# A change to a kernel

A Trainium2 kernel in raw Bass. Each change is traced through the code before it is run; then its result is given, and at the end why.

## The inputs

From the reference program:

~~~python
kernel_name = 'mk_adaln_d1_jaxref_r8_f3fc06'
~~~

The reference program's inputs, by name, type and shape:

~~~text
L0_attn_x: float32 [8, 512, 128]
L0_attn_norm_w: float32 [128]
L0_attn_W_v: float32 [128, 128]
L0_attn_W_a: float32 [2176, 128]
L0_attn_W_out: float32 [128, 128]
L0_ffn_router_weight: float32 [8, 128]
L0_ffn_router_bias: float32 [8]
L0_ffn_gate_up_proj: float32 [8, 512, 128]
L0_ffn_gate_up_proj_bias: float32 [8, 512]
L0_ffn_down_proj: float32 [8, 128, 256]
L0_ffn_down_proj_bias: float32 [8, 128]
L0_c: float32 [8, 128]
L0_wmod: float32 [128, 768]
~~~

## The kernel

This version passes the check below. Parts that the changes do not touch are left out, as marked.

~~~python
from contextlib import ExitStack
import concourse.bass as bass
from concourse import mybir
F32 = mybir.dt.float32
ALU = mybir.AluOpType
ACT = mybir.ActivationFunctionType
AX_X = mybir.AxisListType.X
P = 128
EPS = 1e-5
ALPHA = 1.702
LIMIT = 7.0
TOP_K = 4
FLOOR = 0.25
SILU_LIMIT = 11.914 / (1.0 + 2.718281828459045 ** -11.914)
class Event:
    def __init__(self, sem, per):
        self.sem, self.per = sem, per
    def at(self, c, n):
        return c * self.per + n
def is_first(c):
    return isinstance(c, int) and c == 0
def adaln_block(nc, x, norm_w, w_v, w_a, w_out, router_w, router_b, gu_w, gu_b, down_w, down_b, cond, w_mod, out):
    B, T, D = x.shape
    E, I2, _ = gu_w.shape
    I = I2 // 2
    KI = I // P
    HI = D
    M = w_a.shape[0] // D - 1
    H = D // M
    M1 = M + 1
    NG = HI * M1
    NL = NG + D
    TS = P // B
    TILES = 2
    CS = TILES * TS
    NC = T // CS
    N = TILES * P
    ROW = M * M1
    BH = B * H
    LC = 512
    KL = -(-NL // LC)
# ... lines 42 to 47 left out
    with ExitStack() as ctx:
        def sb(name, shape):
            return ctx.enter_context(nc.sbuf_tensor(name, shape, F32))
        def sem(name):
            return ctx.enter_context(nc.semaphore(name))
        def event(name, per):
            return Event(sem(name), per)
# ... lines 55 to 69 left out
        wgu = sb("wgu", [P, E, I2])
        wd = sb("wd", [P, E, KI, D])
        wo = sb("wo", [P, D])
        rw = sb("rw", [P, E])
        bgu = sb("bgu", [P, E, 2 * KI])
        bd = sb("bd", [E, D])
        rb = sb("rb", [P, E])
        mod = sb("mod", [P, 6, D])
        g_abs = sb("g_abs", [P, D])
        ident = sb("ident", [P, P])
        lower = sb("lower", [P, E, E])
        minus_half = sb("minus_half", [P, 1])
        eps_mean = sb("eps_mean", [P, 1])
        eps_sum = sb("eps_sum", [P, 1])
        xg = sb("xg", [P, TILES, D])
        st1 = sb("st1", [P, TILES, 6])
        mv1 = sb("mv1", [P, TILES, 2])
        ve1 = sb("ve1", [P, TILES, 1])
        rs1 = sb("rs1", [P, TILES, 1])
        xh = sb("xh", [P, TILES, D])
        hh = sb("hh", [P, TILES, D])
        res = sb("res", [P, TILES, D])
        sq_junk = sb("sq_junk", [P, TILES, D])
        ms = sb("ms", [P, TILES, 1])
        me = sb("me", [P, TILES, 1])
        rms = sb("rms", [P, TILES, 1])
        ht = sb("ht", [P, N])
        lg = sb("lg", [P, TILES, NG])
        vv = sb("vv", [P, TILES, HI])
        nmax = sb("nmax", [P, TILES, HI])
# ... lines 100 to 106 stand in the diff
        yt_tok = sb("yt_tok", [P, TILES, HI])
        yt = sb("yt", [P, N])
        r_in = sb("r_in", [P, TILES, D])
        go = sb("go", [P, TILES, D])
        xn = sb("xn", [P, TILES, D])
        st2 = sb("st2", [P, TILES, 6])
        mv2 = sb("mv2", [P, TILES, 2])
        ve2 = sb("ve2", [P, TILES, 1])
        rs2 = sb("rs2", [P, TILES, 1])
# ... lines 116 to 137 stand in the diff
        yacc = sb("yacc", [P, TILES, D])
# ... lines 139 to 147 stand in the diff
            return ps[:, 7, j * P:(j + 1) * P]
        in_c, in_wmod, in_nw, in_wa = sem("in_c"), sem("in_wmod"), sem("in_nw"), sem("in_wa")
# ... lines 150 to 157 left out
        x_in = [event(f"x_in{j}", 16) for j in range(TILES)]
        st1_ok, mv1_ok = event("st1_ok", TILES), event("mv1_ok", TILES)
        ve1_ok, rs1_ok = event("ve1_ok", 1), event("rs1_ok", 1)
        xh_ok, hm_ok, h_ok = event("xh_ok", TILES), event("hm_ok", 1), event("h_ok", 1)
        gh_ok, res_ok = event("gh_ok", 1), event("res_ok", 1)
        res_st = [event(f"res_st{j}", 16) for j in range(TILES)]
        ms_ok, me_ok, rms_ok = event("ms_ok", TILES), event("me_ok", 1), event("rms_ok", 1)
        ht_ps, ht_ok = event("ht_ps", 1), event("ht_ok", 1)
        lg_ps, lg_ev = event("lg_ps", TILES * KL), event("lg_ev", TILES * KL)
# ... lines 167 to 169 left out
        zs_ok, rz_ok, rv_ok = event("zs_ok", TILES * H), event("rz_ok", TILES), event("rv_ok", TILES)
# ... lines 171 to 173 left out
        scan = event("scan", STEP_INCS * CS)
# ... lines 175 to 178 left out
        r_ld = [event(f"r_ld{j}", 16) for j in range(TILES)]
        go_ok, xn_ok = event("go_ok", TILES), event("xn_ok", 1)
# ... lines 181 to 192 stand in the diff
        gu_done = event("gu_done", 2 * E)
        sg_ok, up_ok = event("sg_ok", E), event("up_ok", E)
        clamp_ok = event("clamp_ok", E)
        act_ok = event("act_ok", KI * E)
        dn_done = event("dn_done", E)
        weighted_ok, acc_ok = event("weighted_ok", E), event("acc_ok", E)
        gy_ok, ro_ok = event("gy_ok", 1), event("ro_ok", 1)
        out_st = [event(f"out_st{j}", 16) for j in range(TILES)]
        block = ctx.enter_context(nc.Block())
        DEPTH = 7
# ... lines 203 to 213 stand in the diff
        N_GROUPS = N_WA + E + E * KI // 4 + 1
        def wl_dst(j0, n):
            v = wl[:, 0:NG].rearrange("p (r j) -> p j r", j=M1)
            return v[:, j0:j0 + n, :]
        def wl_src(bank, n):
            return ps[:, bank, 0:n * P].rearrange("p (j r) -> p j r", j=n)
        @block.sync
        def _(sp):
# ... lines 222 to 231 left out
            def run(a, g, e, s, p, m, o):
# ... lines 233 to 303 left out
        def _(pool):
# ... lines 305 to 314 left out
            def both(row):
                return mod[:, row, :].unsqueeze(1).broadcast_to([P, TILES, D])
            def inv_sqrt(src, eps, mid, dst, mid_ok, dst_ok, c):
                nc.gpsimd.tensor_tensor(mid[:, :, 0], src, eps[:, :].broadcast_to([P, TILES]), ALU.add
                                        ).then_inc(mid_ok.sem, 1)
# ... lines 320 to 333 stand in the diff
                pool.wait_ge(nmax_ok.sem, nmax_ok.at(g, H * j + H // 2 * (part + 1)))
                v = lg[:, j, :].rearrange("p (r k) -> p r k", k=M1)[:, lo:hi, :]
                nc.gpsimd.tensor_tensor(v, v, nmax[:, j, lo:hi].unsqueeze(2).broadcast_to([P, HI // 2, M1]),
                                        ALU.add).then_inc(sub_ok.sem, 1)
            def first_h(a):
                if is_first(a):
                    pool.wait_ge(mod_ready, 1)
                else:
                    pool.wait_ge(ht_ps.sem, ht_ps.at(a - 1, 1))
                pool.wait_ge(xh_ok.sem, xh_ok.at(a, TILES))
                nc.gpsimd.tensor_tensor(hh[:, :, :], xh[:, :, :], both(1), ALU.mult).then_inc(hm_ok.sem, 1)
                pool.wait_ge(hm_ok.sem, hm_ok.at(a, 1))
                nc.gpsimd.tensor_tensor(hh[:, :, :], hh[:, :, :], both(0), ALU.add).then_inc(h_ok.sem, 1)
            def residual(a):
# ... lines 348 to 353 stand in the diff
            def new_residual(p):
                pool.wait_ge(go_ok.sem, go_ok.at(p, TILES))
                if not is_first(p):
                    pool.wait_ge(xm_ld.sem, xm_ld.at(p, 0))
                for j in range(TILES):
                    pool.wait_ge(r_ld[j].sem, r_ld[j].at(p, 16))
                nc.gpsimd.tensor_tensor(xn[:, :, :], go[:, :, :], r_in[:, :, :], ALU.add).then_inc(xn_ok.sem, 1)
            def second_h(p):
                pool.wait_ge(xh2_ok.sem, xh2_ok.at(p, TILES))
                nc.gpsimd.tensor_tensor(h2[:, :, :], xh2[:, :, :], both(4), ALU.mult).then_inc(hm2_ok.sem, 1)
                pool.wait_ge(hm2_ok.sem, hm2_ok.at(p, 1))
                nc.gpsimd.tensor_tensor(h2[:, :, :], h2[:, :, :], both(3), ALU.add).then_inc(h2_ok.sem, 1)
            def accumulate(m, k):
                pool.wait_ge(weighted_ok.sem, weighted_ok.at(m, k + 1))
                if k == 0:
                    pool.wait_ge(bias_ok.sem, bias_ok.at(m, 1))
                else:
# ... lines 371 to 426 stand in the diff
            act.wait_ge(in_c, 16)
            nc.scalar.activation(c_tmp[:, 0, :], c_rows[:, :], ACT.Exp, scale=-1.0).then_inc(c_step, 1)
            for k in range(6):
                act.wait_ge(mod_ps, 2)
                src = ps[:, 6 + k // 4, (k % 4) * P:(k % 4 + 1) * P]
                if k in (1, 4):
                    nc.scalar.activation(mod[:, k, :], src, ACT.Copy, bias=1.0).then_inc(mod_step, 1)
# ... lines 434 to 441 left out
            for n in range(1, N_GROUPS):
# ... lines 443 to 446 left out
                if n < N_WA:
                    last = nc.scalar.activation(wl_dst(*WA_GROUPS[n - 1]), wl_src(bank, 4), ACT.Copy,
                                                scale=nws[:, 0:1])
# ... lines 450 to 464 left out
            def logits_out(g, n):
# ... lines 466 to 472 left out
                if k < KL - 1:
                    nc.scalar.activation(lg[:, j, k * LC:(k + 1) * LC], ps[:, bank, :], ACT.Copy,
                                         scale=rms[:, j, :]).then_inc(lg_ev.sem, 1)
                else:
                    w = NG - k * LC
                    nc.scalar.activation(lg[:, j, k * LC:NG], ps[:, bank, 0:w], ACT.Copy, scale=rms[:, j, :])
                    if not is_first(g):
# ... lines 480 to 500 stand in the diff
                if k >= 2:
                    act.wait_ge(acc_ok.sem, acc_ok.at(m, k - 1))
# ... lines 503 to 517 stand in the diff
                    if g is not None and k < KL:
                        logits_out(g, 2 * k)
                    if m is not None:
                        if k == 1:
                            act.wait_ge(b_ps.sem, b_ps.at(m, 1))
                            if not is_first(m):
                                act.wait_ge(gy_ok.sem, gy_ok.at(m - 1, 1))
                            nc.scalar.activation(yacc[:, :, :].rearrange("p j d -> p (j d)"), ps[:, 6, 0:N],
                                                 ACT.Copy).then_inc(bias_ok.sem, 1)
                        if k >= 1:
                            weigh_expert(m, k - 1)
                    if g is not None and k < KL:
                        logits_out(g, 2 * k + 1)
                    if k == 2 and p is not None:
                        act.wait_ge(yt_ps.sem, yt_ps.at(p, 1))
                        nc.scalar.activation(yt[:, :], ps[:, 6, 0:N], ACT.Copy).then_inc(yt_ok.sem, 1)
                    if k == 3 and a is not None:
                        act.wait_ge(h_ok.sem, h_ok.at(a, 1))
                        for j in range(TILES):
                            nc.scalar.activation(sq_junk[:, j, :], hh[:, j, :], ACT.Square,
                                                 accum_out=ms[:, j, :]).then_inc(ms_ok.sem, 1)
                    if k == 5 and a is not None:
                        act.wait_ge(ht_ps.sem, ht_ps.at(a, 1))
# ... lines 541 to 553 stand in the diff
        def _(dve):
            dve.wait_ge(c_step, 1)
            nc.vector.tensor_scalar(c_tmp[:, 1, :], c_tmp[:, 0, :], 1.0, None, ALU.add).then_inc(c_step, 1)
# ... lines 557 to 559 left out
            nc.vector.tensor_tensor(c_rows[:, :], c_rows[:, :], c_tmp[:, 2, :], ALU.mult).then_inc(c_step, 1)
# ... lines 561 to 609 left out
            def normalise(dst, src, mv, rs, rs_ok, dst_ok, c, j):
                dve.wait_ge(rs_ok.sem, rs_ok.at(c, 1))
                nc.vector.tensor_scalar(dst[:, j, :], src[:, j, :], mv[:, j, 0:1], rs[:, j, :],
                                        ALU.subtract, ALU.mult).then_inc(dst_ok.sem, 1)
            def row_max(g, j, h):
                done = -(-(h + 1) * M * M1 // LC)
                dve.wait_ge(lg_ev.sem, lg_ev.at(g, KL * j + done))
                nc.vector.tensor_reduce(nmax[:, j, h * M:(h + 1) * M],
                                        lg[:, j, h * M * M1:(h + 1) * M * M1].rearrange("p (r k) -> p r k", k=M1),
                                        AX_X, ALU.max, negate=True).then_inc(nmax_ok.sem, 1)
            def row_sum(e, j, h):
                if h == 0:
                    dve.wait_ge(exp_ok.sem, exp_ok.at(e, j + 1))
                nc.vector.tensor_reduce(zs[:, j, h * M:(h + 1) * M],
                                        ex[:, j, h * M * M1:(h + 1) * M * M1].rearrange("p (r k) -> p r k", k=M1),
                                        AX_X, ALU.add).then_inc(zs_ok.sem, 1)
            def row_inverse(e, j):
                dve.wait_ge(zs_ok.sem, zs_ok.at(e, H * (j + 1)))
# ... lines 628 to 636 stand in the diff
                    dve.wait_ge(g_ld[j].sem, g_ld[j].at(s, 16))
                if not (is_first(s) and t == 0):
                    dve.wait_ge(scan.sem, scan.at(s, STEP_INCS * t))
                nc.vector.tensor_tensor(
                    prod[:, :].rearrange("p (i k) -> p i k", k=M1),
                    gates[:, t, :].rearrange("p (i k) -> p i k", k=M1),
                    state[:, (t - 1) % TS, :].unsqueeze(1).broadcast_to([BH, M, M1]), ALU.mult).then_inc(scan.sem, 1)
            def scan_sums(s, t):
                dve.wait_ge(scan.sem, scan.at(s, STEP_INCS * t + 1))
                nc.vector.tensor_reduce(state[:, t % TS, 1:M1], prod[:, :].rearrange("p (i k) -> p i k", k=M1),
                                        AX_X, ALU.add).then_inc(scan.sem, 1)
            def scan_out(s, j):
                if not is_first(s):
                    dve.wait_ge(y_st[j].sem, y_st[j].at(s, 0))
# ... lines 651 to 703 stand in the diff
                nc.vector.tensor_scalar(up[:, k % 2, :], up[:, k % 2, :], 1.0 + LIMIT, 1.0 - LIMIT,
                                        ALU.min, ALU.max).then_inc(clamp_ok.sem, 1)
            def hidden(m, k, q):
                if q == 0:
                    dve.wait_ge(sg_ok.sem, sg_ok.at(m, k + 1))
                    dve.wait_ge(clamp_ok.sem, clamp_ok.at(m, k + 1))
                    if k >= 2:
                        dve.wait_ge(dn_done.sem, dn_done.at(m, k - 1))
# ... lines 712 to 799 stand in the diff
            pe.wait_ge(consts, CONSTS)
            pe.wait_ge(c_step, 4)
            nc.tensor.transpose(ps[:, 5, 0:B], c_rows[:, :], ident[0:B, 0:B]).then_inc(c_t, 1)
            pe.wait_ge(c_step, 5)
            pe.wait_ge(in_wmod, 16)
            nc.tensor.matmul(ps[:, 6, :], c_tok[:, :], wmod_sb[:, 0:512], start=True, stop=True).then_inc(mod_ps, 1)
# ... lines 806 to 845 left out
            def logits(g, n):
# ... lines 847 to 849 left out
                if n >= 2:
                    pe.wait_ge(lg_ev.sem, lg_ev.at(g, n - 1))
                elif not is_first(g):
                    pe.wait_ge(lg_ev.sem, lg_ev.at(g - 1, TILES * KL + n - 1))
                w = min(LC, NL - k * LC)
                nc.tensor.matmul(ps[:, n % 2, 0:w], ht[:, j * P:(j + 1) * P], wl[:, k * LC:k * LC + w], start=True,
                                 stop=True).then_inc(lg_ps.sem, 1)
            def gate_up(m, k):
# ... lines 858 to 873 stand in the diff
                pe.wait_ge(act_ok.sem, act_ok.at(m, KI * (k + 1)))
                if k >= 1:
                    pe.wait_ge(weighted_ok.sem, weighted_ok.at(m, k))
                elif not is_first(m):
                    pe.wait_ge(weighted_ok.sem, weighted_ok.at(m - 1, E))
# ... lines 879 to 883 left out
            def run(a, g, e, s, p, m, o):
                for k in range(E):
                    if m is not None:
                        gate_up(m, k)
                    if g is not None and k < KL:
                        logits(g, 2 * k)
# ... lines 890 to 896 stand in the diff
                        for j in range(TILES):
                            last = nc.tensor.matmul(bank_a(j), combt[:, j * P:(j + 1) * P], bd[:, :], start=True, stop=True)
# ... lines 899 to 901 left out
                    if g is not None and k < KL:
# ... lines 903 to 926 left out
                    if p is not None and k == 6:
# ... lines 928 to 931 left out
                        pe.wait_ge(h2_ok.sem, h2_ok.at(p, 1))
                        for j in range(TILES):
# ... lines 934 to 942 stand in the diff
                    down(m, E - 1)
            whole(pe, run)
# ... lines 945 to 966 left out
~~~

## The check

Each version is built for the chip and then run in the instruction-level simulator with its race detector on. The run must end, and the outputs must be finite and agree with the reference within bounds. A version can fail by a data race, a semaphore race, a deadlock, NaN or inf, wrong values, a read of memory that it has not written, or a refusal by the build. The simulator fills memory that was never written with NaN and refuses most reads of bytes that still belong to an earlier tile. The race detector takes semaphore waits and drains, with what follows from them, as order. Queue order serves between TensorE's matmuls and transposes, except in the row-tile case below; on another engine it does not order a compute instruction's write after an earlier compute instruction's read, whatever the distance. It also counts as data races, when nothing orders them, two engines on one PSUM bank and 32-partition quadrant, reads included; two matmuls from different row tiles of one tiling mode into one bank and quadrant; and two Pool instructions in which different Q7 cores both read or both write the same 16 partitions, the cores being counted from each operand's start partition. A wait on an engine's compute instruction covers its earlier compute instructions. Most reads of SBUF or PSUM bytes last written under another tensor's name are refused, padding included.

## Change 1, to the kernel above

~~~diff
--- before.py
+++ after.py
@@ -100,7 +100,6 @@
         ex = sb("ex", [P, TILES, NG])
         zs = sb("zs", [P, TILES, HI])
         rz = sb("rz", [P, TILES, HI])
-        rv = sb("rv", [P, TILES, HI])
         gates = sb("gates", [BH, CS, ROW])
         ys = sb("ys", [BH, TILES, TS, M])
         prod = sb("prod", [BH, ROW])
@@ -116,22 +115,16 @@
         xm = sb("xm", [P, TILES, D])
         xh2 = sb("xh2", [P, TILES, D])
         h2 = sb("h2", [P, TILES, D])
-        h2t_next = sb("h2t_next", [P, N])
-        h2t = sb("h2t", [P, N])
+        h2t = sb("h2t", [P, 2, N])
         rl = sb("rl", [P, TILES, E])
         rmx = sb("rmx", [P, TILES])
         rgt = sb("rgt", [P, TILES, E, E])
-        req = sb("req", [P, TILES, E, E])
-        rank = sb("rank", [P, TILES, E])
-        chosen = sb("chosen", [P, TILES, E])
         rdl = sb("rdl", [P, TILES, E])
         rex = sb("rex", [P, TILES, E])
-        rsl = sb("rsl", [P, TILES, E])
         rsum = sb("rsum", [P, TILES])
         rrec = sb("rrec", [P, TILES])
-        comb = sb("comb", [P, TILES, E])
+        comb = sb("comb", [P, 2, TILES, E])
         combt = sb("combt", [E, N])
-        sg = sb("sg", [P, 2, KI * N])
         up = sb("up", [P, 2, KI * N])
         act_t = sb("act_t", [P, 2, KI * N])
         weighted = sb("weighted", [P, 2, TILES, D])
@@ -139,9 +132,14 @@
         gy = sb("gy", [P, TILES, D])
         res_out = sb("res_out", [P, TILES, D])
         ps = ctx.enter_context(nc.psum_tensor("ps", [P, 8, 512], F32))
-        def gu_ps(e, which):
-            return ps[:, 2 + (2 * e + which) % 3, :]
+        def gu_ps(m, k, which):
+            return ps[:, 2 + (2 * (m * E + k) + which) % 3, :]
         state = ps[0:BH, 5, 0:TS * M1].rearrange("p (t k) -> p t k", k=M1)
+        free = TS * M1
+        rl_ps = ps[:, 5, free:free + TILES * E].rearrange("p (j e) -> p j e", j=TILES)
+        rank = ps[:, 5, free + TILES * E:free + 2 * TILES * E].rearrange("p (j e) -> p j e", j=TILES)
+        rsl = ps[:, 5, free + 2 * TILES * E:free + 3 * TILES * E].rearrange("p (j e) -> p j e", j=TILES)
+        req = ps[:, 5, free + 3 * TILES * E:free + (3 + E) * TILES * E].rearrange("p (j e f) -> p j e f", j=TILES, e=E)
         def bank_a(j):
             return ps[:, 6, j * P:(j + 1) * P]
         def dn_ps(j):
@@ -181,12 +179,11 @@
         st2_ok, mv2_ok = event("st2_ok", TILES), event("mv2_ok", TILES)
         ve2_ok, rs2_ok = event("ve2_ok", 1), event("rs2_ok", 1)
         xh2_ok, hm2_ok, h2_ok = event("xh2_ok", TILES), event("hm2_ok", 1), event("h2_ok", 1)
-        h2t_ps, h2t_next_ok = event("h2t_ps", 1), event("h2t_next_ok", 1)
+        h2t_ps, h2t_ok = event("h2t_ps", 1), event("h2t_ok", 1)
         r_ps = event("r_ps", 1)
-        rank_in = event("rank_in", 7)
+        rank_in = event("rank_in", 8)
         rex_ok = event("rex_ok", 1)
         xm_ld = event("xm_ld", 16)
-        h2t_ok = event("h2t_ok", 1)
         weigh = event("weigh", 5)
         combt_ps, combt_ok, b_ps = event("combt_ps", 1), event("combt_ok", 1), event("b_ps", 1)
         bias_ok = event("bias_ok", 1)
@@ -203,11 +200,7 @@
         def whole(eng, run):
             def peeled(it):
                 run(*[it - d if 0 <= it - d < NC else None for d in range(DEPTH)])
-            for it in range(DEPTH):
-                peeled(it)
-            with eng.Fori(DEPTH, NC) as it:
-                run(*[it - d for d in range(DEPTH)])
-            for it in range(NC, NC + DEPTH - 1):
+            for it in range(NC + DEPTH - 1):
                 peeled(it)
         WA_GROUPS = [(1, 4), (5, 4), (9, 4), (13, 4)]
         N_WA = 1 + len(WA_GROUPS)
@@ -320,14 +313,17 @@
                 pool.wait_ge(mid_ok.sem, mid_ok.at(c, 1))
                 nc.gpsimd.tensor_tensor(dst[:, :, 0], mid[:, :, 0], minus_half[:, :].broadcast_to([P, TILES]), ALU.pow
                                         ).then_inc(dst_ok.sem, 1)
+            def gate_value(e, j):
+                pool.wait_ge(zs_ok.sem, zs_ok.at(e, H * (j + 1)))
+                v = ex[:, j, :].rearrange("p (r k) -> p r k", k=M1)
+                nc.gpsimd.tensor_tensor(v[:, :, 0], v[:, :, 0], vv[:, j, :], ALU.mult).then_inc(rv_ok.sem, 1)
             def norm_gates(e, j, part):
                 if part == 0:
+                    pool.wait_ge(rz_ok.sem, rz_ok.at(e, j + 1))
                     pool.wait_ge(rv_ok.sem, rv_ok.at(e, j + 1))
                 lo, hi = part * HI // 2, (part + 1) * HI // 2
                 v = ex[:, j, :].rearrange("p (r k) -> p r k", k=M1)[:, lo:hi, :]
-                nc.gpsimd.tensor_tensor(v[:, :, 0], v[:, :, 0], rv[:, j, lo:hi], ALU.mult)
-                nc.gpsimd.tensor_tensor(v[:, :, 1:M1], v[:, :, 1:M1],
-                                        rz[:, j, lo:hi].unsqueeze(2).broadcast_to([P, HI // 2, M]),
+                nc.gpsimd.tensor_tensor(v, v, rz[:, j, lo:hi].unsqueeze(2).broadcast_to([P, HI // 2, M1]),
                                         ALU.mult).then_inc(norm_ok.sem, 1)
             def sub_max(g, j, part):
                 lo, hi = part * HI // 2, (part + 1) * HI // 2
@@ -348,6 +344,7 @@
                 if not is_first(a):
                     for j in range(TILES):
                         pool.wait_ge(res_st[j].sem, res_st[j].at(a, 0))
+                pool.wait_ge(h_ok.sem, h_ok.at(a, 1))
                 nc.gpsimd.tensor_tensor(res[:, :, :], hh[:, :, :], both(2), ALU.mult).then_inc(gh_ok.sem, 1)
                 pool.wait_ge(gh_ok.sem, gh_ok.at(a, 1))
                 nc.gpsimd.tensor_tensor(res[:, :, :], res[:, :, :], xg[:, :, :], ALU.add).then_inc(res_ok.sem, 1)
@@ -371,56 +368,66 @@
                     pool.wait_ge(acc_ok.sem, acc_ok.at(m, k))
                 nc.gpsimd.tensor_tensor(yacc[:, :, :], yacc[:, :, :], weighted[:, k % 2, :, :], ALU.add
                                         ).then_inc(acc_ok.sem, 1)
+            def finish(o):
+                accumulate(o, E - 1)
+                pool.wait_ge(acc_ok.sem, acc_ok.at(o, E))
+                nc.gpsimd.tensor_tensor(gy[:, :, :], yacc[:, :, :], both(5), ALU.mult).then_inc(gy_ok.sem, 1)
+                if not is_first(o):
+                    for j in range(TILES):
+                        pool.wait_ge(out_st[j].sem, out_st[j].at(o, 0))
+                pool.wait_ge(xm_ld.sem, xm_ld.at(o, 16))
+                pool.wait_ge(gy_ok.sem, gy_ok.at(o, 1))
+                nc.gpsimd.tensor_tensor(res_out[:, :, :], gy[:, :, :], xm[:, :, :], ALU.add).then_inc(ro_ok.sem, 1)
             def run(a, g, e, s, p, m, o):
-                for k in range(E):
-                    if m is not None and k >= 1:
-                        accumulate(m, k - 1)
-                    if k == 2 and a is not None:
-                        pool.wait_ge(mv1_ok.sem, mv1_ok.at(a, TILES))
-                        inv_sqrt(mv1[:, :, 1], eps_mean, ve1, rs1, ve1_ok, rs1_ok, a)
-                    if e is not None:
-                        if k == 2:
-                            norm_gates(e, 0, 0)
-                            norm_gates(e, 0, 1)
-                        if k == 4:
-                            norm_gates(e, 1, 0)
-                            norm_gates(e, 1, 1)
-                    if k == 3 and a is not None:
-                        first_h(a)
-                    if k == 4 and p is not None:
-                        new_residual(p)
-                    if k == 5:
-                        if p is not None:
-                            pool.wait_ge(mv2_ok.sem, mv2_ok.at(p, TILES))
-                            inv_sqrt(mv2[:, :, 1], eps_mean, ve2, rs2, ve2_ok, rs2_ok, p)
-                        if a is not None:
-                            pool.wait_ge(ms_ok.sem, ms_ok.at(a, TILES))
-                            if g is not None:
-                                pool.wait_ge(lg_ev.sem, lg_ev.at(g, TILES * KL))
-                            inv_sqrt(ms[:, :, 0], eps_sum, me, rms, me_ok, rms_ok, a)
-                        if g is not None:
-                            sub_max(g, 0, 0)
-                    if k == 6:
-                        if p is not None:
-                            second_h(p)
-                        if g is not None:
-                            sub_max(g, 0, 1)
-                        if a is not None:
-                            residual(a)
-                    if k == 7 and g is not None:
-                        sub_max(g, 1, 0)
+                if a is not None:
+                    pool.wait_ge(mv1_ok.sem, mv1_ok.at(a, TILES))
+                    inv_sqrt(mv1[:, :, 1], eps_mean, ve1, rs1, ve1_ok, rs1_ok, a)
+                    first_h(a)
+                if o is not None:
+                    finish(o)
+                if e is not None:
+                    gate_value(e, 0)
+                    norm_gates(e, 0, 0)
+                    norm_gates(e, 0, 1)
+                    gate_value(e, 1)
+                if m is not None:
+                    accumulate(m, 0)
+                if e is not None:
+                    norm_gates(e, 1, 0)
+                    norm_gates(e, 1, 1)
+                if m is not None:
+                    accumulate(m, 1)
+                if a is not None:
+                    residual(a)
+                if g is not None:
+                    sub_max(g, 0, 0)
+                if p is not None:
+                    new_residual(p)
+                if m is not None:
+                    accumulate(m, 2)
+                if g is not None:
+                    sub_max(g, 0, 1)
+                if p is not None:
+                    pool.wait_ge(mv2_ok.sem, mv2_ok.at(p, TILES))
+                    inv_sqrt(mv2[:, :, 1], eps_mean, ve2, rs2, ve2_ok, rs2_ok, p)
+                if m is not None:
+                    accumulate(m, 3)
+                if g is not None:
+                    sub_max(g, 1, 0)
+                if p is not None:
+                    second_h(p)
+                if a is not None:
+                    pool.wait_ge(ms_ok.sem, ms_ok.at(a, TILES))
+                    if g is not None:
+                        pool.wait_ge(lg_ev.sem, lg_ev.at(g, TILES * KL))
+                    inv_sqrt(ms[:, :, 0], eps_sum, me, rms, me_ok, rms_ok, a)
+                if m is not None:
+                    accumulate(m, 4)
                 if g is not None:
                     sub_max(g, 1, 1)
                 if m is not None:
-                    accumulate(m, E - 1)
-                    pool.wait_ge(acc_ok.sem, acc_ok.at(m, E))
-                    nc.gpsimd.tensor_tensor(gy[:, :, :], yacc[:, :, :], both(5), ALU.mult).then_inc(gy_ok.sem, 1)
-                    if not is_first(m):
-                        for j in range(TILES):
-                            pool.wait_ge(out_st[j].sem, out_st[j].at(m, 0))
-                    pool.wait_ge(xm_ld.sem, xm_ld.at(m, 16))
-                    pool.wait_ge(gy_ok.sem, gy_ok.at(m, 1))
-                    nc.gpsimd.tensor_tensor(res_out[:, :, :], gy[:, :, :], xm[:, :, :], ALU.add).then_inc(ro_ok.sem, 1)
+                    accumulate(m, 5)
+                    accumulate(m, 6)
             whole(pool, run)
         @block.scalar
         def _(act):
@@ -480,21 +487,21 @@
                         act.wait_ge(rv_ok.sem, rv_ok.at(g - 1, j + 1))
                     nc.scalar.activation(vv[:, j, :], ps[:, bank, w:w + D], ACT.Copy,
                                          scale=rms[:, j, :]).then_inc(lg_ev.sem, 1)
-            def silu_and_up(m, k):
+            def up_and_silu(m, k):
                 act.wait_ge(gu_done.sem, gu_done.at(m, 2 * k + 1))
                 if k >= 2:
                     act.wait_ge(act_ok.sem, act_ok.at(m, KI * (k - 1)))
                 elif not is_first(m):
                     act.wait_ge(act_ok.sem, act_ok.at(m - 1, KI * (E + k - 1)))
                 for q in range(KI):
-                    last = nc.scalar.activation(sg[:, k % 2, q * N:(q + 1) * N], gu_ps(k, 0)[:, q * N:(q + 1) * N],
-                                                ACT.Silu, bias=bgu[:, k, q:q + 1], scale=ALPHA)
-                last.then_inc(sg_ok.sem, 1)
+                    last = nc.scalar.activation(up[:, k % 2, q * N:(q + 1) * N], gu_ps(m, k, 0)[:, q * N:(q + 1) * N],
+                                                ACT.Identity, bias=bgu[:, k, KI + q:KI + q + 1])
+                last.then_inc(up_ok.sem, 1)
                 act.wait_ge(gu_done.sem, gu_done.at(m, 2 * k + 2))
                 for q in range(KI):
-                    last = nc.scalar.activation(up[:, k % 2, q * N:(q + 1) * N], gu_ps(k, 1)[:, q * N:(q + 1) * N],
-                                                ACT.Identity, bias=bgu[:, k, KI + q:KI + q + 1])
-                last.then_inc(up_ok.sem, 1)
+                    cols = gu_ps(m, k, 1)[:, q * N:(q + 1) * N]
+                    last = nc.scalar.activation(cols, cols, ACT.Silu, bias=bgu[:, k, q:q + 1], scale=ALPHA)
+                last.then_inc(sg_ok.sem, 1)
             def weigh_expert(m, k):
                 act.wait_ge(dn_done.sem, dn_done.at(m, k + 1))
                 act.wait_ge(weigh.sem, weigh.at(m, 5))
@@ -503,15 +510,17 @@
                 elif not is_first(m):
                     act.wait_ge(acc_ok.sem, acc_ok.at(m - 1, E + k - 1))
                 for j in range(TILES):
-                    last = nc.scalar.activation(weighted[:, k % 2, j, :], dn_ps(j), ACT.Copy, scale=comb[:, j, k:k + 1])
+                    last = nc.scalar.activation(weighted[:, k % 2, j, :], dn_ps(j), ACT.Copy, scale=comb[:, m % 2, j, k:k + 1])
                 last.then_inc(weighted_ok.sem, 1)
             def run(a, g, e, s, p, m, o):
                 if e is not None:
                     for j in range(TILES):
                         softmax_exp(e, j)
+                if o is not None:
+                    weigh_expert(o, E - 1)
                 for k in range(E):
                     if m is not None:
-                        silu_and_up(m, k)
+                        up_and_silu(m, k)
                         if k == 1:
                             act.wait_ge(combt_ps.sem, combt_ps.at(m, 1))
                             nc.scalar.activation(combt[:, :], ps[0:E, 6, 0:N], ACT.Copy).then_inc(combt_ok.sem, 1)
@@ -541,13 +550,11 @@
                         nc.scalar.activation(ht[:, :], ps[:, 6, 0:N], ACT.Copy).then_inc(ht_ok.sem, 1)
                     if k == 6 and p is not None:
                         act.wait_ge(h2t_ps.sem, h2t_ps.at(p, 1))
-                        if m is not None:
-                            act.wait_ge(h2t_ok.sem, h2t_ok.at(m, 1))
-                        nc.scalar.activation(h2t_next[:, :], ps[:, 6, 0:N], ACT.Copy).then_inc(h2t_next_ok.sem, 1)
-                if m is not None:
-                    weigh_expert(m, E - 1)
+                        if p >= 2:
+                            act.wait_ge(gu_done.sem, gu_done.at(p - 2, 2 * E))
+                        nc.scalar.activation(h2t[:, p % 2, :], ps[:, 6, 0:N], ACT.Copy).then_inc(h2t_ok.sem, 1)
                 if p is not None:
-                    act.wait_ge(rank_in.sem, rank_in.at(p, 7))
+                    act.wait_ge(rank_in.sem, rank_in.at(p, 5))
                     nc.scalar.activation(rex[:, :, :], rdl[:, :, :], ACT.Exp).then_inc(rex_ok.sem, 1)
             whole(act, run)
         @block.vector
@@ -628,9 +635,6 @@
                 if not is_first(e):
                     dve.wait_ge(norm_ok.sem, norm_ok.at(e - 1, 2 * j + 2))
                 nc.vector.reciprocal(rz[:, j, :], zs[:, j, :]).then_inc(rz_ok.sem, 1)
-            def row_value(e, j):
-                dve.wait_ge(rz_ok.sem, rz_ok.at(e, j + 1))
-                nc.vector.tensor_tensor(rv[:, j, :], rz[:, j, :], vv[:, j, :], ALU.mult).then_inc(rv_ok.sem, 1)
             def scan_products(s, t):
                 if t % TS == 0:
                     j = t // TS
@@ -651,53 +655,52 @@
                 dve.wait_ge(scan.sem, scan.at(s, STEP_INCS * TS * (j + 1)))
                 nc.vector.tensor_copy(ys[:, j, :, :], state[0:BH, :, 1:M1]).then_inc(ys_ok.sem, 1)
             def router_ranks(p, n):
-                other = rl[:, :, :].unsqueeze(2).broadcast_to([P, TILES, E, E])
+                other = rl_ps.unsqueeze(2).broadcast_to([P, TILES, E, E])
                 own = rl[:, :, :].unsqueeze(3).broadcast_to([P, TILES, E, E])
                 if n == 0:
                     dve.wait_ge(r_ps.sem, r_ps.at(p, 1))
-                    nc.vector.tensor_tensor(rl[:, :, :],
-                                            ps[:, 6, 0:N].rearrange("p (j c) -> p j c", j=TILES)[:, :, 0:E],
-                                            rb[:, :].unsqueeze(1).broadcast_to([P, TILES, E]), ALU.add
-                                            ).then_inc(rank_in.sem, 1)
+                    logit = ps[:, 6, 0:N].rearrange("p (j c) -> p j c", j=TILES)[:, :, 0:E]
+                    bias = rb[:, :].unsqueeze(1).broadcast_to([P, TILES, E])
+                    nc.vector.tensor_tensor(rl[:, :, :], logit, bias, ALU.add).then_inc(rank_in.sem, 1)
+                    nc.vector.tensor_tensor(rl_ps, logit, bias, ALU.add).then_inc(rank_in.sem, 1)
                 elif n == 1:
-                    dve.wait_ge(rank_in.sem, rank_in.at(p, 1))
-                    nc.vector.tensor_reduce(rmx[:, :], rl[:, :, :], AX_X, ALU.max).then_inc(rank_in.sem, 1)
-                    nc.vector.tensor_tensor(req[:, :, :, :], other, own, ALU.is_equal).then_inc(rank_in.sem, 1)
+                    dve.wait_ge(rank_in.sem, rank_in.at(p, 2))
+                    nc.vector.tensor_reduce(rmx[:, :], rl_ps, AX_X, ALU.max).then_inc(rank_in.sem, 1)
+                    nc.vector.tensor_tensor(req, other, own, ALU.is_equal).then_inc(rank_in.sem, 1)
                 elif n == 2:
-                    dve.wait_ge(rank_in.sem, rank_in.at(p, 3))
-                    nc.vector.tensor_tensor(rdl[:, :, :], rl[:, :, :], rmx[:, :].unsqueeze(2).broadcast_to([P, TILES, E]),
+                    dve.wait_ge(rank_in.sem, rank_in.at(p, 4))
+                    nc.vector.tensor_tensor(rdl[:, :, :], rl_ps, rmx[:, :].unsqueeze(2).broadcast_to([P, TILES, E]),
                                             ALU.subtract).then_inc(rank_in.sem, 1)
-                    nc.vector.tensor_tensor(req[:, :, :, :], req[:, :, :, :],
-                                            lower[:, :, :].unsqueeze(1).broadcast_to([P, TILES, E, E]), ALU.mult
+                    nc.vector.tensor_tensor(req, req, lower[:, :, :].unsqueeze(1).broadcast_to([P, TILES, E, E]), ALU.mult
                                             ).then_inc(rank_in.sem, 1)
                 elif n == 3:
                     nc.vector.tensor_tensor(rgt[:, :, :, :], other, own, ALU.is_gt).then_inc(rank_in.sem, 1)
                 else:
-                    dve.wait_ge(rank_in.sem, rank_in.at(p, 6))
-                    nc.vector.tensor_tensor(rgt[:, :, :, :], rgt[:, :, :, :], req[:, :, :, :], ALU.add
-                                            ).then_inc(rank_in.sem, 1)
+                    dve.wait_ge(rank_in.sem, rank_in.at(p, 7))
+                    nc.vector.tensor_tensor(rgt[:, :, :, :], rgt[:, :, :, :], req, ALU.add).then_inc(rank_in.sem, 1)
             def combine_weights(m, n):
                 if n == 0:
-                    dve.wait_ge(rank_in.sem, rank_in.at(m, 7))
-                    nc.vector.tensor_reduce(rank[:, :, :], rgt[:, :, :, :], AX_X, ALU.add).then_inc(weigh.sem, 1)
+                    dve.wait_ge(rank_in.sem, rank_in.at(m, 8))
+                    nc.vector.tensor_reduce(rank, rgt[:, :, :, :], AX_X, ALU.add).then_inc(weigh.sem, 1)
                 elif n == 1:
                     dve.wait_ge(weigh.sem, weigh.at(m, 1))
                     dve.wait_ge(rex_ok.sem, rex_ok.at(m, 1))
-                    nc.vector.scalar_tensor_tensor(out=rsl[:, :, :].rearrange("p j e -> p (j e)"),
-                                                   in0=rank[:, :, :].rearrange("p j e -> p (j e)"), scalar=TOP_K - 0.5,
+                    nc.vector.scalar_tensor_tensor(out=rsl.rearrange("p j e -> p (j e)"),
+                                                   in0=rank.rearrange("p j e -> p (j e)"), scalar=TOP_K - 0.5,
                                                    in1=rex[:, :, :].rearrange("p j e -> p (j e)"), op0=ALU.is_lt,
                                                    op1=ALU.mult).then_inc(weigh.sem, 1)
                 elif n == 2:
                     dve.wait_ge(weigh.sem, weigh.at(m, 2))
-                    nc.vector.tensor_reduce(rsum[:, :], rsl[:, :, :], AX_X, ALU.add).then_inc(weigh.sem, 1)
+                    nc.vector.tensor_reduce(rsum[:, :], rsl, AX_X, ALU.add).then_inc(weigh.sem, 1)
                 elif n == 3:
                     dve.wait_ge(weigh.sem, weigh.at(m, 3))
                     nc.vector.reciprocal(rrec[:, :], rsum[:, :]).then_inc(weigh.sem, 1)
                 else:
                     dve.wait_ge(weigh.sem, weigh.at(m, 4))
-                    if not is_first(m):
-                        dve.wait_ge(weighted_ok.sem, weighted_ok.at(m - 1, E))
-                    nc.vector.tensor_tensor(comb[:, :, :], rsl[:, :, :], rrec[:, :].unsqueeze(2).broadcast_to([P, TILES, E]),
+                    if m >= 2:
+                        dve.wait_ge(weighted_ok.sem, weighted_ok.at(m - 2, E))
+                    nc.vector.tensor_tensor(comb[:, m % 2, :, :], rsl,
+                                            rrec[:, :].unsqueeze(2).broadcast_to([P, TILES, E]),
                                             ALU.mult).then_inc(weigh.sem, 1)
             def clamp_up(m, k):
                 dve.wait_ge(up_ok.sem, up_ok.at(m, k + 1))
@@ -712,88 +715,74 @@
                     elif not is_first(m):
                         dve.wait_ge(dn_done.sem, dn_done.at(m - 1, E + k - 1))
                 cols = slice(q * N, (q + 1) * N)
-                nc.vector.scalar_tensor_tensor(out=act_t[:, k % 2, cols], in0=sg[:, k % 2, cols], scalar=SILU_LIMIT,
+                nc.vector.scalar_tensor_tensor(out=act_t[:, k % 2, cols], in0=gu_ps(m, k, 1)[:, cols], scalar=SILU_LIMIT,
                                                in1=up[:, k % 2, cols], op0=ALU.min, op1=ALU.mult).then_inc(act_ok.sem, 1)
             def aggregate(st, mv, st_ok, mv_ok, c, j):
                 dve.wait_ge(st_ok.sem, st_ok.at(c, j + 1))
                 dve.sem_inc(passed_dve, 1)
                 nc.vector.bn_aggr(mv[:, j, :], st[:, j, :]).then_inc(mv_ok.sem, 1)
-            def between(k, n, a, g, e, p, m):
+            def between(u, a, g, e, p, m):
                 if m is not None:
-                    if n == 3:
-                        clamp_up(m, k)
-                    if n == 5:
-                        hidden(m, k, 0)
-                    if n == 6:
-                        hidden(m, k, 1)
+                    if u in (10, 12, 14, 16, 18):
+                        combine_weights(m, (u - 10) // 2)
+                    if u >= 22 and u < 22 + 9 * E:
+                        k, r = (u - 22) // 9, (u - 22) % 9
+                        if r == 0:
+                            clamp_up(m, k)
+                        if r in (3, 4):
+                            hidden(m, k, r - 3)
                 if e is not None:
-                    if k == 0 and n in (8, 9, 10, 11):
-                        row_sum(e, 0, n - 8)
-                    if k == 1 and n in (0, 1, 2, 4):
-                        row_sum(e, 0, 4 + min(n, 3))
-                    if k == 1 and n == 9:
+                    if 9 <= u < 17:
+                        row_sum(e, 0, u - 9)
+                    if u == 18:
                         row_inverse(e, 0)
-                    if k == 1 and n == 11:
-                        row_value(e, 0)
-                    if k == 2 and n in (0, 1, 2, 4, 7, 8, 9, 10):
-                        row_sum(e, 1, (0, 1, 2, 4, 7, 8, 9, 10).index(n))
-                    if k == 3 and n == 0:
+                    if 19 <= u < 27:
+                        row_sum(e, 1, u - 19)
+                    if u == 28:
                         row_inverse(e, 1)
-                    if k == 3 and n == 2:
-                        row_value(e, 1)
                 if g is not None:
-                    if k == 3 and n in (4, 7, 8, 9):
-                        row_max(g, 0, (4, 7, 8, 9).index(n))
-                    if k == 4 and n in (0, 1, 2, 4):
-                        row_max(g, 0, 4 + (0, 1, 2, 4).index(n))
-                    if k == 5 and n in (4, 9, 10, 11):
-                        row_max(g, 1, (4, 9, 10, 11).index(n))
-                    if k == 6 and n in (0, 1, 2, 4):
-                        row_max(g, 1, 4 + (0, 1, 2, 4).index(n))
+                    if 33 <= u < 49 and u % 2:
+                        row_max(g, 0, (u - 33) // 2)
+                    if 53 <= u < 69 and u % 2:
+                        row_max(g, 1, (u - 53) // 2)
                 if a is not None:
-                    if k == 1 and n in (7, 8):
-                        dve.wait_ge(x_in[n - 7].sem, x_in[n - 7].at(a, 16))
-                        nc.vector.bn_stats(st1[:, n - 7, :], xg[:, n - 7, :]).then_inc(st1_ok.sem, 1)
-                    if k == 1 and n == 10:
+                    if u in (1, 2):
+                        dve.wait_ge(x_in[u - 1].sem, x_in[u - 1].at(a, 16))
+                        nc.vector.bn_stats(st1[:, u - 1, :], xg[:, u - 1, :]).then_inc(st1_ok.sem, 1)
+                    if u == 4:
                         for j in range(TILES):
                             aggregate(st1, mv1, st1_ok, mv1_ok, a, j)
-                    if k == 2 and n == 11:
+                    if u == 8:
                         for j in range(TILES):
                             normalise(xh, xg, mv1, rs1, rs1_ok, xh_ok, a, j)
                 if p is not None:
-                    if k == 3 and n in (10, 11):
+                    if u in (44, 46):
+                        j = (u - 44) // 2
                         dve.wait_ge(o_ps.sem, o_ps.at(p, 1))
-                        nc.vector.tensor_tensor(go[:, n - 10, :], bank_a(n - 10), mod[:, 2, :], ALU.mult
+                        nc.vector.tensor_tensor(go[:, j, :], bank_a(j), mod[:, 2, :], ALU.mult
                                                 ).then_inc(go_ok.sem, 1)
-                    if k == 4 and n in (9, 10):
+                    if u in (54, 56):
+                        j = (u - 54) // 2
                         dve.wait_ge(xn_ok.sem, xn_ok.at(p, 1))
-                        nc.vector.bn_stats(st2[:, n - 9, :], xn[:, n - 9, :]).then_inc(st2_ok.sem, 1)
-                    if k == 5 and n == 0:
+                        nc.vector.bn_stats(st2[:, j, :], xn[:, j, :]).then_inc(st2_ok.sem, 1)
+                    if u == 58:
                         for j in range(TILES):
                             aggregate(st2, mv2, st2_ok, mv2_ok, p, j)
-                    if k == 5 and n in (7, 8):
-                        normalise(xh2, xn, mv2, rs2, rs2_ok, xh2_ok, p, n - 7)
-                    if k == 7 and n in (4, 7, 8, 9, 10):
-                        router_ranks(p, (4, 7, 8, 9, 10).index(n))
-                if m is not None and k == 0 and n in (0, 1, 2, 4, 7):
-                    combine_weights(m, (0, 1, 2, 4, 7).index(n))
+                    if u in (68, 69):
+                        normalise(xh2, xn, mv2, rs2, rs2_ok, xh2_ok, p, u - 68)
+                    if u in (86, 87, 90, 92, 93):
+                        router_ranks(p, (86, 87, 90, 92, 93).index(u))
             def run(a, g, e, s, p, m, o):
                 for t in range(CS):
-                    k, n = t // (CS // E), 3 * (t % (CS // E))
                     if s is not None:
                         scan_products(s, t)
-                    between(k, n, a, g, e, p, m)
+                    between(3 * t, a, g, e, p, m)
                     if s is not None:
                         scan_sums(s, t)
                         if t % TS == TS - 1:
                             scan_out(s, t // TS)
-                    between(k, n + 1, a, g, e, p, m)
-                    between(k, n + 2, a, g, e, p, m)
-                if p is not None:
-                    dve.wait_ge(h2t_next_ok.sem, h2t_next_ok.at(p, 1))
-                    if m is not None:
-                        dve.wait_ge(gu_done.sem, gu_done.at(m, 2 * E))
-                    nc.vector.tensor_copy(h2t[:, :], h2t_next[:, :]).then_inc(h2t_ok.sem, 1)
+                    between(3 * t + 1, a, g, e, p, m)
+                    between(3 * t + 2, a, g, e, p, m)
             whole(dve, run)
         @block.tensor
         def _(pe):
@@ -858,16 +847,14 @@
                 if k == 0:
                     pe.wait_ge(h2t_ok.sem, h2t_ok.at(m, 1))
                 for which in range(2):
-                    if which == 0 and k >= 2:
-                        pe.wait_ge(up_ok.sem, up_ok.at(m, k - 1))
-                    elif which == 1 and k >= 1:
-                        pe.wait_ge(sg_ok.sem, sg_ok.at(m, k))
-                    elif not is_first(m):
-                        pe.wait_ge(sg_ok.sem, sg_ok.at(m - 1, E))
-                        pe.wait_ge(up_ok.sem, up_ok.at(m - 1, E))
+                    if which == 0 and m * E + k >= 2:
+                        pe.wait_ge(act_ok.sem, act_ok.at(m, KI * (k - 1)))
+                    elif which == 1 and m * E + k >= 1:
+                        pe.wait_ge(up_ok.sem, up_ok.at(m, k))
+                    rows = (1 - which) * I
                     for q in range(KI):
-                        last = nc.tensor.matmul(gu_ps(k, which)[:, q * N:(q + 1) * N],
-                                                wgu[:, k, which * I + q * P:which * I + (q + 1) * P], h2t[:, :],
+                        last = nc.tensor.matmul(gu_ps(m, k, which)[:, q * N:(q + 1) * N],
+                                                wgu[:, k, rows + q * P:rows + (q + 1) * P], h2t[:, m % 2, :],
                                                 start=True, stop=True)
                     last.then_inc(gu_done.sem, 1)
             def down(m, k):
@@ -890,7 +877,7 @@
                     if m is not None and k == 1:
                         pe.wait_ge(weigh.sem, weigh.at(m, 5))
                         for j in range(TILES):
-                            last = nc.tensor.transpose(bank_a(j)[0:E, :], comb[:, j, :], ident[:, :])
+                            last = nc.tensor.transpose(bank_a(j)[0:E, :], comb[:, m % 2, j, :], ident[:, :])
                         last.then_inc(combt_ps.sem, 1)
                         down(m, 0)
                         pe.wait_ge(combt_ok.sem, combt_ok.at(m, 1))
@@ -934,9 +921,9 @@
                             last = nc.tensor.transpose(bank_a(j), h2[:, j, :], ident[:, :])
                         last.then_inc(h2t_ps.sem, 1)
                     if p is not None and k == 7:
-                        pe.wait_ge(h2t_next_ok.sem, h2t_next_ok.at(p, 1))
-                        for j in range(TILES):
-                            last = nc.tensor.matmul(bank_a(j)[:, 0:E], h2t_next[:, j * P:(j + 1) * P], rw[:, :],
+                        pe.wait_ge(h2t_ok.sem, h2t_ok.at(p, 1))
+                        for j in range(TILES):
+                            last = nc.tensor.matmul(bank_a(j)[:, 0:E], h2t[:, p % 2, j * P:(j + 1) * P], rw[:, :],
                                                     start=True, stop=True)
                         last.then_inc(r_ps.sem, 1)
                 if m is not None:
~~~

### Trace

1. Hunks in order.
 - Tensors: `rv`, `h2t_next`, `req`, `rank`, `chosen`, `rsl`, `sg` leave SBUF; `h2t` and `comb` gain two slots.
 - PSUM: `gu_ps` rotates by `m * E + k`; `rl_ps`, `rank`, `rsl`, `req` move into bank 5 behind `state`.
 - Events: `rank_in` 8, `h2t_ok` now from ACT. `whole` is fully unrolled.
 - Pool: `gate_value`, `norm_gates`, a wait in `residual`, `finish(o)`, reordered `run`.
 - ACT: up first, Silu in place in PSUM, `weigh_expert(o, E - 1)` early, `h2t` written directly.
 - DVE: router in PSUM, `row_value` and the final copy gone, schedule by `u`.
 - PE: new `gate_up` waits, slots of `comb` and `h2t`.

2. Shapes. `WA_GROUPS` ends at 16, so M1 = 17, M = 16; D = 128 gives H = 8, NG = 2176, KL = 5. The old `3 * (t % (CS // E))` with n to 11 gives CS = 32, so TS = 16, B = 8, BH = 64; u runs 0..95. The last used u is 93, and `hidden(m, 7, 1)` falls at 89, so nothing drops off.

3. Does bank 5 overflow? `free` = 272; `rl_ps` 272..287, `rank` 288..303, `rsl` 304..319, `req` 128 more to 447. Under 512. After setup the printed users of bank 5 are all DVE, so no second engine meets it there.

4. Does a DVE operation take two PSUM tensors? The Trainium skill's PSUM page says a second PSUM tensor input reads as zeros. `other` is PSUM while `own` is `rl` in SBUF; `req` meets `lower` or `rgt`; `rank` meets `rex`; `rsl` meets `rrec`; `gu_ps(m, k, 1)` meets `up`; `logit` meets `bias`. One each. All are fp32, so the 4-byte write rule holds.

5. `rank_in` counts: n=0 gives 1, 2; n=1 gives `rmx` 3, `req` 4; n=2 gives `rdl` 5, product 6; n=3 gives 7; n=4 gives 8. ACT's wait on 5 covers `rdl`; n=4's wait on 7 covers the product and `rgt`; `combine_weights` waits 8. Reuse: the next `rl_ps` write follows the wait on 7, which covers the `is_gt` read. `rsl` is rewritten after `weigh.at(m + 1, 1)` = 5m+6, beyond the read at 5m+5. `rdl` is rewritten after `rex_ok` was waited for. Closed.

6. `gu_ps`, with n = mE+k and slot i = 2n+which. Up slot 2n reuses the bank of 2n-3, the gate of n-2, read by `hidden`; `act_ok.at(m, KI * (k - 1))` = KI(n-1) covers it, also at k=0. Gate slot 2n+1 reuses 2n-2, the up of n-1; `up_ok.at(m, k)` = n covers it. First trips: slots 0, 1, 2 take banks 2, 3, 4; slot 3 takes bank 2 after `up_ok` 1. Rows `(1 - which) * I` match the biases `KI + q` and `q`. The in-place Silu finishes both halves before `sg_ok`, which `hidden` waits for. ACT and DVE do not meet on one bank.

7. `h2t[:, p % 2]` rewritten at p: readers of p-2 are `gate_up(p - 2)` and the router matmul before it on PE. `gu_done.at(p - 2, 2 * E)` covers both. `comb[m % 2]`: `weighted_ok.at(m - 2, E)` covers the ACT reads, and the PE transpose of m-2 through `combt_ps`. All indices are Python ints now, so `% 2` and `>= 2` work.

8. `rv` removed: column 0 becomes exp·`vv`, then times `rz`, the same product. `gate_value` waits for 8(j+1) row sums, so no sum sees the altered column. `vv` is overwritten only after `rv_ok.at(g - 1, j + 1)`, now a Pool increment after its read. `norm_gates` waits for `rv_ok` and `rz_ok`.

9. The DVE wait on `rz_ok` left with `row_value`. Can the next `row_sum` overwrite `zs` unordered behind the reciprocal's read? In the next iteration `scan_sums` waits on `scan` at t=0, a later DVE increment, before u=9. At the first e, s=0 already runs in that iteration. Closed.

10. Pool hazards. `residual` reads `hh` behind the added `h_ok` wait. `gy` is rewritten in `finish(o)` after `acc_ok.at(o, E)`; those adds follow the previous `res_out` add in Pool's queue, so its read is covered. `yacc` is refilled by ACT behind `gy_ok.at(m - 1, 1)`. The `hh` rewrite waits for `ht_ps`; the Square reads are covered by `ms_ok`, and Pool's own by `gh_ok`.

11. Deadlock, a middle iteration. ACT starts with `weigh_expert(o, 7)`, which needs the previous iteration's `down(o, 7)` and `acc_ok.at(o, 6)`, already issued. Pool's `first_h` needs DVE u=8; `finish(o)` needs that early ACT result; `gate_value(e, 0)` needs u=16. `down(m, 0)` needs `weighted_ok.at(m - 1, E)`, issued early by ACT. `logits_out(g, 4)` needs `rv_ok` from u=16; `logits_out(g, 9)` needs u=26. Accumulations need hidden results at u = 26, 35, 44, 53, 62, 71, 80.

12. Late DVE waits. `row_max(g, 0, 7)` at u=47 needs `logits_out` 4, in ACT's k=2, which needs hidden at 26. `go` at u=44 comes after `hidden(m, 2, 1)` in the same call, so an o matmul after `down(m, 2)` can still run. Norm 2 at u=68 needs Pool's `inv_sqrt` behind `accumulate(m, 2)`, satisfied by u=44. `row_max(g, 1, 7)` at u=67 needs n=9, in ACT's k=4, fed from u=53. Router u=86 needs PE k=7, fed by act results no later than u=80. Clamp 7 at u=85 needs ACT past the `h2t` copy, whose source is `second_h` after u=69. No cycle.

13. SP. `ro_ok(o)` now comes in iteration o instead of at the end of m. SP's lines are left out, so its order of the x load, the xm copy and the output store cannot be checked; a store wait ahead of the x load would matter, because `finish` follows `first_h`. The printed waits `xm_ld.at(o, 16)` and `xm_ld.at(p, 0)` fit a copy issued with m.

14. PSUM bank 6: the router's DVE reads precede the next iteration's combt transposes, which wait for `weigh` 5, a later DVE increment. Order holds.

15. Weighing: no printed line yields a race, a wrong value or a refusal. The riskiest new access is the in-place Silu in the three-bank rotation, closed by `pe.wait_ge(act_ok.sem, act_ok.at(m, KI * (k - 1)))`. The remaining doubt is a hang through the unseen SP order. The forecast is a pass.

Verdict before the run: it passes the check (chance of passing: 75 in 100).

### Result

The version passed the check. It also gave the right result on a Trainium2 chip.

## Why change 1 passed

A near version failed with a data race:

~~~text
RaceCondition: Single-core race (core 0)
READ(hh) without proper synchronization with prior op WRITE(hh) which is Pool instruction #16, but this READ is only synchronized with Pool instructions through #15.
Prior Instruction I-1462 :  PL TensorTensor wait:S[hm_ok]>=1 out=[dt.float32@hh_set:[[256, 128], [1, 256]]] in=[dt.float32@hh_set:[[256, 128], [1, 256]], dt.float32@mod_set:[[768, 128], [0, 2], [1, 128]]] op=AluOpType.add  update:S[h_ok]++1
Current Instruction I-1463 :  PL TensorTensor out=[dt.float32@res_set:[[256, 128], [1, 256]]] in=[dt.float32@hh_set:[[256, 128], [1, 256]], dt.float32@mod_set+256:[[768, 128], [0, 2], [1, 128]]] op=AluOpType.mult  update:S[gh_ok]++1
~~~

From that version to this one:

~~~diff
--- before.py
+++ after.py
@@ -345,4 +345,5 @@
                     for j in range(TILES):
                         pool.wait_ge(res_st[j].sem, res_st[j].at(a, 0))
+                pool.wait_ge(h_ok.sem, h_ok.at(a, 1))
                 nc.gpsimd.tensor_tensor(res[:, :, :], hh[:, :, :], both(2), ALU.mult).then_inc(gh_ok.sem, 1)
                 pool.wait_ge(gh_ok.sem, gh_ok.at(a, 1))
~~~

Change 1 moves `residual(a)` well ahead of the `ms_ok` wait. That is where order could most easily have been lost.

In the passing kernel `residual(a)` ran at `k == 6`. By then Pool had executed `pool.wait_ge(ms_ok.sem, ms_ok.at(a, TILES))`, and ACT's Square raises `ms_ok` only after `act.wait_ge(h_ok.sem, h_ok.at(a, 1))`. So Pool's own write of `hh` was covered indirectly. Now the `ms_ok` wait stands later, and with only `a` active `residual` directly follows `first_h`; at a=0 the `res_st` waits are skipped too.

The added `pool.wait_ge(h_ok.sem, h_ok.at(a, 1))` restores the order. Without it the near version raced. The message names the pair: I-1462, the add into `hh` raising `h_ok`, and I-1463, the multiply reading `hh` and raising `gh_ok`. Pool was synchronized only through #15, while the write is #16.

The deciding rule comes from the message: a Pool read of an earlier Pool write needs a completion wait or an explicit drain. The Trainium skill's GPSIMD page states its hazard for partitions that a different core wrote. Here both operands cover 128 partitions under the same names and start, so harm on a chip from the near version is not shown (not run).

The trace in hindsight. The forecast was right. Step 10 decided it: "`residual` reads `hh` behind the added `h_ok` wait".

Step 9's "At the first e, s=0 already runs in that iteration" is loosely worded but true, since "that iteration" is the next one. `run(a, g, e, s, p, m, o)` gives e offset 2 and s offset 3, so s=0 first runs beside e=1. That is the first overwrite of `zs`, so the conclusion holds.

Step 11 is false in "ACT starts with `weigh_expert(o, 7)`": when e is active, two `softmax_exp(e, j)` calls come first. They belong to the no-cycle argument, which the pass bears out.

Step 13 rested on left-out SP lines; the pass settles its doubt about a hang for the run made.

To carry over. When a reordering moves a Pool read of a Pool-written buffer ahead of a wait on another engine that had covered the write indirectly, check that a wait covering the write, such as one on the write's own semaphore, or an explicit drain now precedes the read, above all in the first iteration, where other stages are absent.
